# Phase 1 layer-norm slots in the fill schedule, and removal of several semaphore names in phases 0 to 2

A Trainium2 kernel in raw Bass, reviewed for correctness before it was run.

## The reference

~~~python
import numpy as np
import jax
import jax.numpy as jnp
def _softmax(x, axis=-1):
    return jax.nn.softmax(x, axis=axis)
def _gelu(x):
    return jax.nn.gelu(x, approximate=True)
def _silu(x):
    return jax.nn.silu(x)
def _sigmoid(x):
    return jax.nn.sigmoid(x)
def _layernorm(x, axis=-1, eps=1e-05):
    m = jnp.mean(x, axis=axis, keepdims=True)
    v = jnp.var(x, axis=axis, keepdims=True)
    return (x - m) / jnp.sqrt(v + eps)
def _scatter_add(tgt, idx, src, axis=0):
    return tgt.at[idx].add(src)
def _segment_sum(src, seg, n):
    return jax.ops.segment_sum(src, seg, n)
kernel_name = 'mk_hybrid_d1_jaxref_r4_d09ad8'
def setup_inputs(seed: int=0):
    np.random.seed(seed)
    _w = jnp.asarray
    def _L0_attn_a_setup():
        import jax, jax.numpy as jnp
        import numpy as np
        HEADS = 32
        key = jax.random.key(seed)
        ks = jax.random.split(key, 5)
        H = 1024
        B, S = (2, 512)
        w_scale = 1.0 / np.sqrt(H)
        return {'x': jax.random.normal(ks[0], (B, S, H), dtype=jnp.float32), 'attn_qkvw': jax.random.normal(ks[1], (H, 3 * H), dtype=jnp.float32) * w_scale, 'attn_qkvb': jax.random.normal(ks[2], (3 * H,), dtype=jnp.float32) * 0.02, 'attn_ow': jax.random.normal(ks[3], (H, H), dtype=jnp.float32) * w_scale, 'attn_ob': jax.random.normal(ks[4], (H,), dtype=jnp.float32) * 0.02}
    _L0_attn_a_in = _L0_attn_a_setup()
    def _L0_attn_b_setup():
        import jax, jax.numpy as jnp
        import numpy as np
        HDC_DIM = 1024
        N_HEADS = 4
        HEAD_DIM = HDC_DIM // N_HEADS
        def _ste_sign(w):
            alpha = jnp.mean(jnp.abs(w), axis=-1, keepdims=True)
            hard = alpha * jnp.sign(w)
            hard = jnp.where(hard == 0, alpha, hard)
            return jax.lax.stop_gradient(hard - w) + w
        key = jax.random.key(seed)
        kx, kq, kk, kv = jax.random.split(key, 4)
        B, T = (4, 512)
        x = jax.random.normal(kx, (B, T, HDC_DIM), dtype=jnp.float32)
        bv_q = jax.random.normal(kq, (N_HEADS, HEAD_DIM), dtype=jnp.float32) * 0.02
        bv_k = jax.random.normal(kk, (N_HEADS, HEAD_DIM), dtype=jnp.float32) * 0.02
        bv_v = jax.random.normal(kv, (N_HEADS, HEAD_DIM), dtype=jnp.float32) * 0.02
        return {'x': x, 'bv_q': bv_q, 'bv_k': bv_k, 'bv_v': bv_v}
    _L0_attn_b_in = _L0_attn_b_setup()
    def _L0_ffn_setup():
        import jax, jax.numpy as jnp
        import numpy as np
        IN_F = 1024
        OUT_F = 1024
        N_CLUSTERS = 64
        THRESHOLD = 0.01
        TEMPERATURE = 0.1
        BATCH, SEQ = (4, 512)
        key = jax.random.key(seed)
        k1, k2, k3, k4, k5 = jax.random.split(key, 5)
        s = 1.0 / np.sqrt(IN_F)
        return {'input': jax.random.normal(k1, (BATCH, SEQ, IN_F), dtype=jnp.float32), 'weight': jax.random.normal(k2, (OUT_F, IN_F), dtype=jnp.float32) * s, 'bias': jax.random.uniform(k3, (OUT_F,), dtype=jnp.float32, minval=-s, maxval=s), 'centroids': jax.random.normal(k4, (N_CLUSTERS, IN_F), dtype=jnp.float32) * s, 'assignments': jax.random.randint(k5, (OUT_F,), 0, N_CLUSTERS, dtype=jnp.int32)}
    _L0_ffn_in = _L0_ffn_setup()
    _d = {'L0_attn_a_x': _L0_attn_a_in['x'], 'L0_attn_a_attn_qkvw': _L0_attn_a_in['attn_qkvw'], 'L0_attn_a_attn_qkvb': _L0_attn_a_in['attn_qkvb'], 'L0_attn_a_attn_ow': _L0_attn_a_in['attn_ow'], 'L0_attn_a_attn_ob': _L0_attn_a_in['attn_ob'], 'L0_attn_b_bv_q': _L0_attn_b_in['bv_q'], 'L0_attn_b_bv_k': _L0_attn_b_in['bv_k'], 'L0_attn_b_bv_v': _L0_attn_b_in['bv_v'], 'L0_ffn_weight': _L0_ffn_in['weight'], 'L0_ffn_bias': _L0_ffn_in['bias'], 'L0_ffn_centroids': _L0_ffn_in['centroids'], 'L0_ffn_assignments': _L0_ffn_in['assignments']}
    _x0 = _d['L0_attn_a_x']
    _d['L0_attn_a_x'] = jax.random.normal(jax.random.fold_in(jax.random.key(seed), 1), (8, 512, 1024), dtype=_x0.dtype)
    del _x0
    return _d
def reference(L0_attn_a_x, L0_attn_a_attn_qkvw, L0_attn_a_attn_qkvb, L0_attn_a_attn_ow, L0_attn_a_attn_ob, L0_attn_b_bv_q, L0_attn_b_bv_k, L0_attn_b_bv_v, L0_ffn_weight, L0_ffn_bias, L0_ffn_centroids, L0_ffn_assignments):
    def _L0_attn_a_ref(x, attn_qkvw, attn_qkvb, attn_ow, attn_ob):
        import jax, jax.numpy as jnp
        import numpy as np
        HEADS = 32
        B, S, H = x.shape
        hd = H // HEADS
        scale = 1.0 / np.sqrt(hd)
        qkv = x @ attn_qkvw + attn_qkvb
        qkv = qkv.reshape(B, S, 3, HEADS, hd)
        q = jnp.transpose(qkv[:, :, 0], (0, 2, 1, 3))
        k = jnp.transpose(qkv[:, :, 1], (0, 2, 1, 3))
        v = jnp.transpose(qkv[:, :, 2], (0, 2, 1, 3))
        scores = jnp.einsum('bhqd,bhkd->bhqk', q, k) * scale
        probs = jax.nn.softmax(scores, axis=-1)
        ctx = jnp.einsum('bhqk,bhkd->bhqd', probs, v)
        ctx = jnp.transpose(ctx, (0, 2, 1, 3)).reshape(B, S, H)
        return ctx @ attn_ow + attn_ob
    def _L0_attn_b_ref(x, bv_q, bv_k, bv_v):
        import jax, jax.numpy as jnp
        import numpy as np
        HDC_DIM = 1024
        N_HEADS = 4
        HEAD_DIM = HDC_DIM // N_HEADS
        def _ste_sign(w):
            alpha = jnp.mean(jnp.abs(w), axis=-1, keepdims=True)
            hard = alpha * jnp.sign(w)
            hard = jnp.where(hard == 0, alpha, hard)
            return jax.lax.stop_gradient(hard - w) + w
        B, T, D = x.shape
        H, HD = (N_HEADS, HEAD_DIM)
        scale = HD ** (-0.5)
        q_bind = _ste_sign(bv_q)
        k_bind = _ste_sign(bv_k)
        v_bind = _ste_sign(bv_v)
        xh = x.reshape(B, T, H, HD)
        Q = xh * q_bind
        K = xh * k_bind
        V = xh * v_bind
        scores = jnp.einsum('bthd,bshd->bhts', Q, K) * scale
        causal = jnp.tril(jnp.ones((T, T), dtype=bool))
        attn = jnp.where(causal, jax.nn.sigmoid(scores * 4.0), 0.0)
        out = jnp.einsum('bhts,bshd->bthd', attn, V)
        return out.reshape(B, T, D)
    def _L0_ffn_ref(input, weight, bias, centroids, assignments):
        import jax, jax.numpy as jnp
        import numpy as np
        IN_F = 1024
        OUT_F = 1024
        N_CLUSTERS = 64
        THRESHOLD = 0.01
        TEMPERATURE = 0.1
        BATCH, SEQ = (4, 512)
        shape = input.shape
        x = input.reshape(-1, shape[-1])
        dots = jax.nn.softmax(x @ centroids.T / TEMPERATURE, axis=-1)
        hits = dots > THRESHOLD
        query_sel = jnp.any(hits, axis=1)
        cluster_sel = jnp.any(hits, axis=0)
        row_sel = cluster_sel[assignments]
        dense = x @ weight.T + bias
        out = jnp.where(query_sel[:, None] & row_sel[None, :], dense, jnp.zeros((), dense.dtype))
        return out.reshape(*shape[:-1], -1)
    x = L0_attn_a_x
    x = x + _L0_attn_a_ref(_layernorm(x, axis=-1), L0_attn_a_attn_qkvw, L0_attn_a_attn_qkvb, L0_attn_a_attn_ow, L0_attn_a_attn_ob)
    x = x + _L0_ffn_ref(_layernorm(x, axis=-1), L0_ffn_weight, L0_ffn_bias, L0_ffn_centroids, L0_ffn_assignments)
    x = x + _L0_attn_b_ref(_layernorm(x, axis=-1), L0_attn_b_bv_q, L0_attn_b_bv_k, L0_attn_b_bv_v)
    x = x + _L0_ffn_ref(_layernorm(x, axis=-1), L0_ffn_weight, L0_ffn_bias, L0_ffn_centroids, L0_ffn_assignments)
    return x
_drawn_inputs = setup_inputs
def setup_inputs(seed=0):
    import zlib
    import numpy as np
    out = dict(_drawn_inputs(seed))
    spreads = {}
    factors = {'L0_attn_b_bv_q': 64.0, 'L0_attn_b_bv_k': 64.0}
    for name, (base, spread) in spreads.items():
        noise = np.random.default_rng([zlib.crc32(name.encode()), seed]).standard_normal(out[name].shape)
        drawn = base * np.exp(spread * noise) if base else spread * noise
        out[name] = jnp.asarray(drawn.astype(out[name].dtype))
    for name, factor in factors.items():
        out[name] = (out[name] * factor).astype(out[name].dtype)
    return out
~~~

## The kernel before

This version passed the check below.

Parts that the change does not touch are left out, as marked.

~~~python
from contextlib import ExitStack
import concourse.bass as bass
from concourse import mybir
P = 128
ALU = mybir.AluOpType
ACT = mybir.ActivationFunctionType
AX = mybir.AxisListType
F32 = mybir.dt.float32
F16 = mybir.dt.float16
I32 = mybir.dt.int32
RMAX = bass.bass_isa.ReduceOp.max
HEADS_A = 32
HEADS_B = 4
LN_EPS = 1e-5
HIT = 0.01
TEMPERATURE = 0.1
EXP_MASK = 0x7F800000
EXP_TWICE = 0x7F000000
ONES_ROW = 16384.0
GH = 4
NC = 64
RING = 8
# ... lines 23 to 121 left out
def hybrid_layer(nc, x, qkvw, qkvb, ow, ob, bvq, bvk, bvv, fw, fb, cent, assign, out):
    B, S, H = x.shape
    C = H // P
    T = S // P
    HD = H // HEADS_A
    G = HEADS_A // GH
    assert HD * GH == P and S == 512 and H == 1024 and G == 8 and T == 4
    TOT = B * HEADS_A
    V1 = 2 * HD + 1
    ctx_d = nc.dram_tensor("ctx_scratch", (B * G, T, P, P), F32).ap()
    x1_d = nc.dram_tensor("x1_scratch", (B * T, P, H), F32).ap()
    x3_d = nc.dram_tensor("x3_scratch", (B * T, P, H), F32).ap()
    wT_d = nc.dram_tensor("wT_scratch", (P, 2, C, H), F16).ap()
    xT1_d = nc.dram_tensor("xT1_scratch", (B * T, P, 2, C, P), F16).ap()
    xT3_d = nc.dram_tensor("xT3_scratch", (B * T, P, 2, C, P), F16).ap()
    x_t = x.rearrange("b (t p) h -> b t p h", p=P)
    out_t = out.rearrange("b (t p) h -> (b t) p h", p=P)
    ctx_t = ctx_d.rearrange("(b g) t p d -> b g t p d", g=G)
    with ExitStack() as top:
        phase_sems = []
        def sem(name):
            phase_sems.append(nc.alloc_semaphore(name=name))
            return phase_sems[-1]
        def end_phase():
            nc.clear_and_free_semaphores(list(phase_sems))
            phase_sems.clear()
            nc.all_engine_barrier()
        def sb(stack, name, shape, dt=F32):
            return stack.enter_context(nc.sbuf_tensor(name, shape, dt))
        def ps(stack, name, shape):
            return stack.enter_context(nc.psum_tensor(name, shape, F32))
        ident = sb(top, "ident", [P, P])
        e_v = sb(top, "e_v", [P, 1])
        s_v = sb(top, "s_v", [P, 1])
        with ExitStack() as p01:
            wqk = sb(p01, "wqk", [P, 2, C, 2 * H], F16)
            wv = sb(p01, "wv", [P, 2, C, H], F16)
            bqk = sb(p01, "bqk", [P, 2 * H // P])
            exp_scale = sb(p01, "exp_scale", [P, 1])
            with ExitStack() as p0:
                stg = sb(p0, "stg", [P, C, 2 * H])
                stgv = sb(p0, "stgv", [P, C, H])
                mx = sb(p0, "mx", [P, 2, C + 1])
                bias = sb(p0, "bias", [P, 3 * H // P])
                m1 = sb(p0, "m1", [P, 2])
                m2 = sb(p0, "m2", [P, 2])
                es = sb(p0, "es", [P, 2])
                sc = sb(p0, "sc", [P, 2])
                qk_in, v_in, b_in = sem("qk_in"), sem("v_in"), sem("b_in")
                p0_max, p0_all, p0_sc, p0_hi, p0_id, p0_vs = (sem(n) for n in ("p0_max", "p0_all", "p0_sc", "p0_hi", "p0_id", "p0_vs"))
                V_LO_POOL = C // 4
                in_c = [sem(f"wc_in{c}") for c in range(C)]
                with nc.Block() as block:
                    @block.sync
                    def _(sp):
                        w_c = qkvw.rearrange("(c p) n -> c p n", p=P)
                        for c in range(C):
                            sp.dma_start(stg[:, c, :], w_c[c, :, 0:2 * H]).then_inc(in_c[c], 16)
                        for c in range(C):
                            sp.dma_start(stgv[:, c, :], w_c[c, :, 2 * H:3 * H]).then_inc(v_in, 16)
                    @block.gpsimd
                    def _(pool):
                        with nc.allow_non_contiguous_dma(reason="a small bias, one feature per partition"):
                            pool.dma_start(bias[:], qkvb.rearrange("(c p) -> p c", p=P)).then_inc(b_in, 16)
                        nc.gpsimd.memset(ident[:], 0.0).then_inc(p0_id, 1)
                        pool.wait_ge(p0_id, 1)
                        nc.gpsimd.affine_select(out=ident[:], in_=ident[:], compare_op=ALU.not_equal, fill=1.0,
                                                base=0, pattern=[[-1, P]], channel_multiplier=1).then_inc(p0_id, 1)
                        for i in range(2):
                            pool.wait_ge(p0_max, (C + 2) * (i + 1))
                            nc.gpsimd.partition_all_reduce(m2[:, i:i + 1], m1[:, i:i + 1], P, RMAX).then_inc(p0_all, 1)
                        pool.wait_ge(p0_sc, 6)
                        for c in range(V_LO_POOL):
                            pool.wait_ge(p0_hi, C + c + 1)
                            nc.gpsimd.tensor_scalar(stgv[:, c, :], stgv[:, c, :], sc[:, 1:2], None, ALU.mult).then_inc(p0_vs, 1)
                            pool.wait_ge(p0_vs, c + 1)
                            nc.gpsimd.tensor_tensor(wv[:, 1, c, :], stgv[:, c, :], wv[:, 0, c, :], ALU.subtract)
                    @block.vector
                    def _(dve):
                        def lo_qk(c):
                            dve.wait_ge(p0_hi, c + 1)
                            dve.scalar_tensor_tensor(out=wqk[:, 1, c, :], in0=stg[:, c, :], scalar=sc[:, 0:1],
                                                     in1=wqk[:, 0, c, :], op0=ALU.mult, op1=ALU.subtract)
                        for i, (w, b) in enumerate(((stg, bias[:, 0:2 * C]), (stgv, bias[:, 2 * C:3 * C]))):
                            for c in range(C):
                                if i == 0:
                                    dve.wait_ge(in_c[c], 16)
                                elif c == 0:
                                    dve.wait_ge(v_in, 16 * C)
                                dve.tensor_reduce(mx[:, i, c:c + 1], w[:, c, :], AX.X, ALU.max, apply_absolute_value=True).then_inc(p0_max, 1)
                            if i == 0:
                                dve.wait_ge(b_in, 16)
                            dve.tensor_reduce(mx[:, i, C:C + 1], b, AX.X, ALU.max, apply_absolute_value=True).then_inc(p0_max, 1)
                            dve.wait_ge(p0_max, (C + 2) * i + C + 1)
# ... lines 216 to 235 left out
                            act.wait_ge(p0_sc, 3 * (i + 1))
                            for c in range(C):
                                nc.scalar.activation(wd[:, 0, c, :], w[:, c, :], ACT.Copy, scale=sc[:, i:i + 1]).then_inc(p0_hi, 1)
            end_phase()
            with ExitStack() as p1:
                xt = sb(p1, "xt", [P, T, H])
                xnT = sb(p1, "xnT", [P, 2, C, S], F16)
                qk_hl = sb(p1, "qk_hl", [P, 2, 2, 2, S], F16)
                qs = sb(p1, "qs", [P, RING, S], F16)
                ks = sb(p1, "ks", [P, RING, S], F16)
                v_sb = sb(p1, "v_sb", [P, T, HEADS_A, V1], F16)
                vg = sb(p1, "vg", [P, 2, T, GH * V1], F16)
                e32 = sb(p1, "e32", [P, 2, 2, S])
                ehi = sb(p1, "ehi", [P, 2, T, S], F16)
                elo = sb(p1, "elo", [P, 2, T, S], F16)
                stage = sb(p1, "stage", [P, 2, 512])
                nmax = sb(p1, "nmax", [P, 2, T])
                nrow = sb(p1, "nrow", [P, 2, T, 2], F16)
                ident16 = sb(p1, "ident16", [P, P], F16)
                sums = sb(p1, "sums", [P, 2, T, V1])
                rsum = sb(p1, "rsum", [P, 2, T])
                ctx = sb(p1, "ctx", [P, 2, T, P])
                st6 = sb(p1, "st6", [P, 2, 2, 6])
                mv = sb(p1, "mv", [P, 2, 2])
                rstd = sb(p1, "rstd", [P, 2])
                mhalf = sb(p1, "mhalf", [P, 1])
                st_ps = ps(p1, "st_ps", [P, 2, 2, S])
                ring_ps = ps(p1, "ring_ps", [P, 2, S])
                ctx_ps = ps(p1, "ctx_ps", [P, 512])
                proj_ps = ps(p1, "proj_ps", [P, 512])
                ctx_v = ctx_ps[:, 0:T * V1].rearrange("p (t v) -> p t v", t=T)
                x_in = [sem(f"x_in{t}") for t in range(T)]
                stack_in = [sem(f"stack_in{r}") for r in range(RING)]
                vg_in = [sem(f"vg_in{i}") for i in range(2)]
                ctx_out = [sem(f"ctx_out{i}") for i in range(2)]
                (ring_full, ring_free, st_full, e32_done, ehi_done, elo_dve, elo_pool, pv_done, sums_done, csum_done,
                 rsum_done, ctx_done, max_done, row_hi, row_done, row_in, proj_full, proj_free, hi_done, split_done,
                 stat_done, aggr_done, var_done, rstd_done, xn_done, const_done, pool_const) = (sem(n) for n in (
                    "ring_full", "ring_free", "st_full", "e32_done", "ehi_done", "elo_dve", "elo_pool", "pv_done",
                    "sums_done", "csum_done", "rsum_done", "ctx_done", "max_done", "row_hi", "row_done", "row_in",
                    "proj_full", "proj_free", "hi_done", "split_done", "stat_done", "aggr_done",
                    "var_done", "rstd_done", "xn_done", "const_done", "pool_const"))
                def use_max(h, c):
                    return 5 * h + (c + 1 if c > 1 else c)
                def use_row(h):
                    return 5 * h + 7
                def over(r):
                    return r + 1 if isinstance(r, int) and r < 2 else r
                def unit_T(b, i):
                    return 32 * b + i
                def unit_QK(b, g, qk):
                    return 32 * b + (8 if isinstance(g, int) and g < 2 else 16) + 2 * g + qk
                def unit_V(b, i):
                    return 32 * b + 12 + i
                def live(h):
                    return not isinstance(h, int) or 0 <= h < TOT
                def leave(table, unit, k, q):
                    table.setdefault((k + q // 4, q % 4), []).insert(0, ("E",) + unit)
                    q = min(k * 4 + q + 1, 43)
                    table.setdefault((q // 4, q % 4), []).append(("S",) + unit)
                def spread(table, unit, k, quarters):
                    n = len(quarters) - 1
                    for i, q in enumerate(quarters[:-1]):
                        table.setdefault((k + q // 4, q % 4), []).append(unit + (24 * i // n, 24 * (i + 1) // n))
                    leave(table, unit, k, quarters[-1])
                def fills(gp, last_row):
                    t = {}
                    fast = [0, 1, 2, 3]
                    if gp is None:
                        for k, (g, qk) in ((3, (3, 0)), (5, (3, 1)), (7, (4, 0)), (9, (4, 1))):
                            spread(t, ("QK", 0, g, qk), k, list(range(8 if k < 9 else 7)))
                    elif gp == 2:
                        for k, qk in ((3, 0), (4, 1)):
                            spread(t, ("QK", 0, 3, qk), k, fast)
                        if not last_row:
                            for i in range(T):
                                t.setdefault((4 + i // 2, 2 * (i % 2)), []).append(("LN", i))
                                t.setdefault((4 + i // 2, 2 * (i % 2) + 1), []).append(("XN", i))
                            for i in range(2 * T):
                                t.setdefault((5 + (i + 2) // 4, (i + 2) % 4), []).append(("T", i))
                                leave(t, ("T", i), 5, i + 3)
                            for i, (g, qk) in enumerate(((-4, 0), (-4, 1), (-3, 0))):
                                spread(t, ("QK", 1, g, qk), 7, [4 * i + j for j in (4, 5, 6, 7)])
                    elif not last_row:
                        units = [("QK", 1, -5, 1)] + [("V", i) for i in range(2 * T)] + \
                                [("QK", 1, -4, 0), ("QK", 1, -4, 1)]
                        for i, u in enumerate(units):
                            q = 8 * (i // 3) + (0, 3, 6)[i % 3] - (i == 8)
                            spread(t, u, 3, [q, q + 1, q + 2])
                    return t
                def whole_phase(eng, prologue, pair):
                    prologue()
                    pair(0, 0, range(0, 3))
                    if B > 1:
                        with eng.Fori(0, B - 1) as b:
                            with eng.Fori(0, 2) as gp:
                                pair(b, gp, range(3, 11))
                            pair(b, 2, range(3, 11))
                            pair(b, 3, range(3, 11))
                    with eng.Fori(0, 2) as gp:
                        pair(B - 1, gp, range(3, 11))
                    pair(B - 1, 2, range(3, 11), True)
                    pair(B - 1, 3, range(3, 11), True)
                with nc.Block() as block:
                    @block.sync
                    def _(sp):
                        def load_x(b, t):
                            wait(sp, proj_full, unit_T(b, 2 * t + 2) - 32)
                            sp.dma_start(xt[:, t, :], x_t[b, t]).then_inc(x_in[t], 16)
                        def stacks(b, gp, o):
                            m = 8 * b + 2 * gp + o
                            if isinstance(m, int) and not m * GH < TOT:
                                return
                            bb, g = (b + 1, 2 * gp + o - G) if isinstance(gp, int) and 2 * gp + o >= G else (b, 2 * gp + o)
                            sp.wait_ge(split_done, unit_QK(bb, g, 1) + 1)
                            for i in range(GH):
                                r = (o % 2) * GH + i
# ... lines 353 to 357 left out
                        def values(b, gp, o):
# ... lines 359 to 361 left out
                            bb, g = (b + 1, 2 * gp + o - G) if isinstance(gp, int) and 2 * gp + o >= G else (b, 2 * gp + o)
                            wait_apart(sp, split_done, unit_V(bb, 2 * T))
                            wait(sp, pv_done, 2 * GH * (m - 1))
                            sp.dma_start(vg[:, o % 2].rearrange("p t (h v) -> p t h v", h=GH),
                                         v_sb[:, :, bass.ds(GH * g, GH), :]).then_inc(vg_in[o % 2], 16)
                        def context(b, gp, o):
                            m = 8 * b + 2 * gp + o
                            sp.wait_ge(ctx_done, GH * (m + 1))
                            sp.dma_start(ctx_d[m].rearrange("t p d -> p t d"), ctx[:, o]).then_inc(ctx_out[o], 16)
                        def prologue():
# ... lines 372 to 399 left out
                    def _(pe):
# ... lines 401 to 410 left out
                        def max_rows(p, k):
                            h = 8 * p + k
                            if not live(h):
                                return
                            pe.wait_ge(row_done, h + 1)
                            wait(pe, ring_free, min(use_row(h) - 2, 5 * TOT - 1) if isinstance(h, int) else use_row(h) - 2)
                            rows = ring_ps[:, use_row(k) % 2, :].bitcast(F16)
# ... lines 418 to 420 left out
                        def scores(p, k, c):
# ... lines 422 to 424 left out
                            if c == 0:
                                pe.wait_ge(row_in, h + 1)
                            if c % 2 == 0:
                                wait(pe, ehi_done, 2 * h - 1 + c // 2 if live(h - 1) else 0)
# ... lines 429 to 432 left out
                        def weighted(p, k, c):
# ... lines 434 to 436 left out
                            if c == 0:
                                wait(pe, sums_done, h)
                                if i == 0:
                                    pe.wait_ge(vg_in[par], 16 * (p + k // RING + 1))
# ... lines 441 to 452 left out
                        def qk_part(bb, g, qk, a, z):
                            if a == 0:
                                wait(pe, proj_free, unit_QK(bb, g, qk))
                                if isinstance(g, int) and g == 0 and qk == 0:
                                    pe.wait_ge(split_done, unit_T(bb, 2 * T))
                            for n in range(a, z):
                                c, (wp, xp) = n // 3, ((0, 0), (0, 1), (1, 0))[n % 3]
                                mm = pe.matmul(proj_ps[:], wqk[:, wp, c, bass.ds(H * qk + P * g, P)], xnT[:, xp, c, :],
                                               start=(n == 0), stop=(n == 23))
                            if z == 24:
                                mm.then_inc(proj_full, 1)
                        def v_part(bb, i, a, z):
                            if a == 0:
                                wait(pe, proj_free, unit_V(bb, i))
                            t, half = i // 2, i % 2
                            for n in range(a, z):
# ... lines 469 to 471 left out
                            if z == 24:
                                mm.then_inc(proj_full, 1)
                        def turn(bb, i):
                            wait(pe, proj_free, unit_T(bb, i))
                            if i % 2 == 0:
                                pe.wait_ge(xn_done, T * bb + i // 2 + 1)
# ... lines 478 to 568 left out
                    def _(dve):
# ... lines 570 to 631 left out
                        def stats(bb, t):
                            dve.wait_ge(x_in[t], 16 * (bb + 1))
                            wait(dve, xn_done, T * bb + t - 1)
                            for i in range(2):
                                dve.bn_stats(st6[:, t % 2, i, :], xt[:, t, S * i:S * i + S]).then_inc(stat_done, 1)
                            wait_apart(dve, stat_done, 2 * (T * bb + t + 1))
                            dve.bn_aggr(mv[:, t % 2], st6[:, t % 2].rearrange("p a b -> p (a b)")).then_inc(aggr_done, 1)
                        def normalise(bb, t):
                            dve.wait_ge(rstd_done, T * bb + t + 1)
                            dve.tensor_scalar(xt[:, t, :], xt[:, t, :], mv[:, t % 2, 0:1], rstd[:, t % 2:t % 2 + 1],
                                              ALU.subtract, ALU.mult).then_inc(xn_done, 1)
                        def prologue():
                            dve.memset(mhalf[:], -0.5).then_inc(const_done, 1)
                            for t in range(T):
                                stats(0, t)
                                if t:
                                    normalise(0, t - 1)
                            normalise(0, T - 1)
                            dve.memset(v_sb[:, :, :, HD:HD + 1], 1.0).then_inc(const_done, 1)
                            dve.tensor_copy(ident16[:], ident[:]).then_inc(const_done, 1)
                            for i in range(2 * T):
                                split_T(0, i)
                            for g in range(2):
                                for qk in range(2):
                                    hi_QK(0, 0, g, qk)
                            dve.memset(ks[3 * HD:3 * HD + 2], ONES_ROW).then_inc(const_done, 1)
                            for i in range(2 * T):
                                hi_V(0, i)
# ... lines 660 to 697 left out
                    def _(pool):
# ... lines 699 to 705 left out
                        def normalise(p, k):
                            h, par, i = 8 * p + k, (k // GH) % 2, k % GH
                            if not live(h):
                                return
                            pool.wait_ge(sums_done, h + 1)
                            nc.gpsimd.tensor_tensor(sums[:, k % 2, :, 0:HD], sums[:, k % 2, :, 0:HD], sums[:, k % 2, :, HD + 1:V1],
                                                    ALU.add).then_inc(csum_done, 1)
                            if i == 0:
                                wait(pool, ctx_out[par], 16 * (p + k // RING))
                            pool.wait_ge(rsum_done, h + 1)
                            pool.wait_ge(csum_done, h + 1)
                            nc.gpsimd.tensor_tensor(ctx[:, par, :, HD * i:HD * i + HD], sums[:, k % 2, :, 0:HD],
                                                    rsum[:, k % 2].unsqueeze(2).to_broadcast([P, T, HD]),
                                                    ALU.mult).then_inc(ctx_done, 1)
                        def inv_deviation(bb, t):
                            n = T * bb + t
                            wait_apart(pool, aggr_done, n + 1)
                            nc.gpsimd.tensor_scalar(rstd[:, t % 2:t % 2 + 1], mv[:, t % 2, 1:2], LN_EPS, None, ALU.add).then_inc(var_done, 1)
                            pool.wait_ge(var_done, n + 1)
                            nc.gpsimd.tensor_tensor(rstd[:, t % 2:t % 2 + 1], rstd[:, t % 2:t % 2 + 1], mhalf[:], ALU.pow).then_inc(rstd_done, 1)
                        def lo_QK(bb, gp, o, qk):
                            pool.wait_ge(hi_done, unit_QK(bb, 2 * gp + o, qk) + 1)
                            nc.gpsimd.tensor_tensor(qk_hl[:, o % 2, qk, 1, :], stage[:, qk], qk_hl[:, o % 2, qk, 0, :],
                                                    ALU.subtract).then_inc(split_done, 1)
                        def lo_V(bb, i):
                            pool.wait_ge(hi_done, unit_V(bb, i) + 1)
                            hs = slice(16 * (i % 2), 16 * (i % 2) + 16)
                            nc.gpsimd.tensor_tensor(v_sb[:, i // 2, hs, HD + 1:V1], stage[:, i % 2].rearrange("p (h d) -> p h d", d=HD),
                                                    v_sb[:, i // 2, hs, 0:HD], ALU.subtract).then_inc(split_done, 1)
                        def prologue():
                            for t in range(T):
# ... lines 737 to 760 left out
                                                lo_V(b + 1, f[2])
                        whole_phase(pool, prologue, pair)
        end_phase()
        with ExitStack() as p234:
            hit_rows = sb(p234, "hit_rows", [NC, H], F16)
            centT = sb(p234, "centT", [P, 2, C, NC], F16)
            fbias = sb(p234, "fbias", [P, H])
            hits = sb(p234, "hits", [P, 2, NC])
            ones = sb(p234, "ones", [P, P])
            qsel = sb(p234, "qsel", [P, 2, B * T])
            e_w = sb(p234, "e_w", [P, 3])
            cent_scale = sb(p234, "cent_scale", [P, 1])
            mhalf = sb(p234, "mhalf2", [P, 1])
            with ExitStack() as p2:
                stg = sb(p2, "stg2", [P, C, H])
                stgw = sb(p2, "stgw", [P, C, H])
                wo = sb(p2, "wo", [P, 2, C, H], F16)
                wT = sb(p2, "wT", [P, 2, C, H], F16)
                cst = sb(p2, "cst", [NC, H])
                asg = sb(p2, "asg", [NC, H], I32)
                asgf = sb(p2, "asgf", [NC, H])
                cid = sb(p2, "cid", [NC, 1], I32)
                cidf = sb(p2, "cidf", [NC, 1])
                mx, m1, m2, sc = (sb(p2, n, [P, 3]) for n in ("mx2", "m12", "m22", "sc2"))
                bv = sb(p2, "bv", [P, H])
                obias = sb(p2, "obias", [P, H])
                inv_o = sb(p2, "inv_o", [P, 1])
                ct = sb(p2, "ct", [P, T, H])
                xb = sb(p2, "xb", [P, T, H])
                cT = sb(p2, "cT", [P, 2, 2, C, P], F16)
                hit = HitTiles(sb, p2, "2")
                cT_ps = ps(p2, "cT_ps", [P, 2, 512])
                o_ps = ps(p2, "o_ps", [P, 2, 512])
                x_ps = ps(p2, "x_ps", [P, 2, 512])
                c_ps = ps(p2, "c_ps", [P, 512])
                (row_in2, half_max, fw_in, ct_in2, max2, all2, sc2, wo_hi, wo_lo, w_turned, w_hi, w_lo, c_turned, c_hi,
                 c_lo, misc2, inv2, cx_done, xb_done, cT_full, cT_hi, cT_lo, o_full, x1_done, id2, cid_done) = (
                    sem(n) for n in ("row_in2", "half_max", "fw_in", "ct_in2", "max2", "all2", "sc2", "wo_hi", "wo_lo",
                                     "w_turned", "w_hi", "w_lo", "c_turned", "c_hi", "c_lo", "misc2", "inv2",
                                     "cx_done", "xb_done", "cT_full", "cT_hi", "cT_lo", "o_full", "x1_done",
                                     "id2", "cid_done"))
                wT_out = sem("wT_out")
                ow_in = [sem(f"ow_in{i}") for i in range(2)]
                tile_in = [sem(f"tile_in{t}") for t in range(T)]
                store2 = [sem(f"store2_{t}") for t in range(T)]
                hs = HitSems(sem, "2")
                def steps(eng, step, first=3):
                    for n in range(-1, first):
                        step(0, n)
                    if B > 1:
                        with eng.Fori(0, B - 1) as b:
                            for k in range(first, first + T):
                                step(b, k)
                    for k in range(first, first + T):
                        step(B - 1, k)
                def tile(b, k):
                    n = T * b + k
                    return not isinstance(n, int) or 0 <= n < T * B, n
                with nc.Block() as block:
                    @block.sync
                    def _(sp):
                        for i in range(2):
                            sp.dma_start(stg[:, 4 * i:4 * i + 4], ow.rearrange("(c p) n -> p c n", p=P)[:, 4 * i:4 * i + 4]).then_inc(ow_in[i], 16)
                        sp.dma_start(cst[:], cent).then_inc(ct_in2, 16)
                        sp.dma_start(bv[:], qkvb[2 * H:3 * H].partition_broadcast(P)).then_inc(row_in2, 16)
                        sp.dma_start(obias[:], ob.partition_broadcast(P)).then_inc(row_in2, 16)
                        sp.dma_start(fbias[:], fb.partition_broadcast(P)).then_inc(row_in2, 16)
                        sp.dma_start(asg[:], assign.partition_broadcast(NC)).then_inc(row_in2, 16)
                        sp.dma_start(stgw[:], fw.rearrange("(o p) i -> p o i", p=P)).then_inc(fw_in, 16)
                        def load(b, k):
                            ok, n = tile(b, k)
                            if not ok:
                                return
                            t = k % T
                            wait(sp, store2[t], 32 * (b + k // T))
                            bb = b + k // T
                            sp.dma_start(ct[:, t].rearrange("p (g d) -> p g d", d=P),
                                         ctx_t[bb, :, t].rearrange("g p d -> p g d")).then_inc(tile_in[t], 16)
                            sp.dma_start(xb[:, t], x_t[bb, t]).then_inc(tile_in[t], 16)
                        def store(b, k):
                            ok, n = tile(b, k)
                            if not ok:
                                return
                            sp.wait_ge(x1_done, 2 * n + 2)
                            sp.dma_start(x1_d[n], ct[:, k % T]).then_inc(store2[k % T], 16)
                            sp.wait_ge(hs.lo, 2 * n + 2)
# ... lines 847 to 860 left out
                    def _(pe):
# ... lines 862 to 872 left out
                        def turn_context(b, k):
                            ok, n = tile(b, k)
                            if not ok:
                                return
                            pe.wait_ge(cx_done, n + 1)
                            if isinstance(n, int) and n == 0:
                                pe.wait_ge(w_lo, 2 * C)
                            for half in range(2):
                                wait(pe, cT_lo, 2 * n - 1 + half if not isinstance(n, int) or n > 0 else 0)
                                for c in range(4):
                                    h0 = P * (4 * half + c)
                                    mm = pe.transpose(cT_ps[:, half, P * c:P * c + P], ct[:, k % T, h0:h0 + P], ident[:])
                                mm.then_inc(cT_full, 1)
                        def project(b, k):
                            ok, n = tile(b, k)
                            if not ok:
                                return
                            pe.wait_ge(cT_lo, 2 * n + 2)
                            if isinstance(n, int) and n == 0:
                                pe.wait_ge(wo_lo, C)
                            for half in range(2):
                                wait(pe, x1_done, 2 * n - 1 + half if not isinstance(n, int) or n > 0 else 0)
                                for i in range(24):
                                    c, (xp, wp) = i // 3, ((0, 0), (0, 1), (1, 0))[i % 3]
                                    mm = pe.matmul(o_ps[:, half, :], cT[:, k % 2, xp, c, :], wo[:, wp, c, 512 * half:512 * half + 512],
                                                   start=(i == 0), stop=(i == 23))
                                mm.then_inc(o_full, 1)
                        def step(b, k):
                            turn_context(b, k + 1)
# ... lines 902 to 904 left out
                            if tile(b, k - 2)[0]:
                                hit_logits(pe, hs, hit, c_ps, centT, tile(b, k - 2)[1], k % 2)
                        pe.wait_ge(c_lo, 1)
                        steps(pe, step)
                    @block.scalar
                    def _(act):
# ... lines 911 to 922 left out
                        def hi_context(b, k):
                            ok, n = tile(b, k)
                            if not ok:
                                return
                            wait(act, o_full, 2 * n - 2)
                            for half in range(2):
                                act.wait_ge(cT_full, 2 * n + half + 1)
                                nc.scalar.activation(cT[:, k % 2, 0, 4 * half:4 * half + 4, :],
                                                     cT_ps[:, half, :].rearrange("p (c n) -> p c n", c=4), ACT.Copy).then_inc(cT_hi, 1)
                        def step(b, k):
                            hi_context(b, k + 1)
# ... lines 934 to 938 left out
                    def _(dve):
                        dve.memset(m1[:], 0.0).then_inc(misc2, 1)
                        dve.memset(mhalf[:], -0.5).then_inc(misc2, 1)
                        dve.memset(hits[:], 0.0).then_inc(misc2, 1)
                        dve.memset(ones[:], 1.0).then_inc(misc2, 1)
                        dve.wait_ge(misc2, 4)
                        for i in range(2):
                            dve.wait_ge(ow_in[i], 16)
# ... lines 947 to 951 left out
                        for c in range(C):
                            dve.wait_ge(wo_hi, c + 1)
                            dve.scalar_tensor_tensor(out=wo[:, 1, c, :], in0=stg[:, c, :], scalar=sc[:, 0:1], in1=wo[:, 0, c, :],
                                                     op0=ALU.mult, op1=ALU.subtract).then_inc(wo_lo, 1)
                        dve.tensor_tensor(inv_o[:], e_w[:, 0:1], e_v[:], ALU.mult).then_inc(inv2, 1)
                        dve.wait_ge(ct_in2, 16)
                        dve.tensor_reduce(m1[0:NC, 1:2], cst[:], AX.X, ALU.max, apply_absolute_value=True).then_inc(max2, 1)
                        dve.wait_ge(all2, 2)
                        n = scale_from_absmax(dve, m2[:, 1:2], e_w[:, 1:2], sc[:, 1:2], sc2, n)
                        dve.tensor_scalar(cent_scale[:], e_w[:, 1:2], 1.0 / TEMPERATURE, None, ALU.mult).then_inc(inv2, 1)
                        dve.wait_ge(c_hi, 1)
                        dve.scalar_tensor_tensor(out=centT[:, 1], in0=c_ps[:, 0:C * NC].rearrange("p (c n) -> p c n", c=C),
                                                 scalar=sc[:, 1:2], in1=centT[:, 0], op0=ALU.mult, op1=ALU.subtract).then_inc(c_lo, 1)
                        dve.wait_ge(row_in2, 64)
                        dve.tensor_scalar(bv[:], bv[:], s_v[:, 0:1], None, ALU.mult).then_inc(inv2, 1)
# ... lines 967 to 1035 left out
            D = H // HEADS_B
# ... lines 1037 to 1587 left out
_INS = ['L0_attn_a_x', 'L0_attn_a_attn_qkvw', 'L0_attn_a_attn_qkvb', 'L0_attn_a_attn_ow', 'L0_attn_a_attn_ob',
        'L0_attn_b_bv_q', 'L0_attn_b_bv_k', 'L0_attn_b_bv_v', 'L0_ffn_weight', 'L0_ffn_bias', 'L0_ffn_centroids',
        'L0_ffn_assignments']
def kernel(**inputs):
# ... lines 1592 to 1597 left out
    for name in _INS:
        a = _np.ascontiguousarray(inputs[name])
        arrays[f"in_{name}_dram"] = a
        args.append(nc.dram_tensor(f"in_{name}_dram", a.shape, _mybir.dt.from_np(a.dtype), kind="ExternalInput").ap())
    shape = inputs['L0_attn_a_x'].shape
    args.append(nc.dram_tensor("out_0_dram", shape, _mybir.dt.float32, kind="ExternalOutput").ap())
# ... lines 1604 to 1607 left out
~~~

## The change

The change moves the next batch row's layer-norm statistics and normalisation to other quarter slots of the attention pipeline. For even t, statistics of tile t+1 are now issued before tile t is normalised, so that Vector has work while GpSimd computes the reciprocal deviation. It puts the statistics at the head of their slots and the normalisation at the tail. It also drops four semaphores (`qk_in`, `max_done`, `pool_const`, `id2`) that the kernel has no use for.

~~~diff
--- before.py
+++ after.py
@@ -166,9 +166,9 @@
                 m1 = sb(p0, "m1", [P, 2])
                 m2 = sb(p0, "m2", [P, 2])
                 es = sb(p0, "es", [P, 2])
                 sc = sb(p0, "sc", [P, 2])
-                qk_in, v_in, b_in = sem("qk_in"), sem("v_in"), sem("b_in")
+                v_in, b_in = sem("v_in"), sem("b_in")
                 p0_max, p0_all, p0_sc, p0_hi, p0_id, p0_vs = (sem(n) for n in ("p0_max", "p0_all", "p0_sc", "p0_hi", "p0_id", "p0_vs"))
                 V_LO_POOL = C // 4
                 in_c = [sem(f"wc_in{c}") for c in range(C)]
                 with nc.Block() as block:
@@ -268,14 +268,14 @@
                 stack_in = [sem(f"stack_in{r}") for r in range(RING)]
                 vg_in = [sem(f"vg_in{i}") for i in range(2)]
                 ctx_out = [sem(f"ctx_out{i}") for i in range(2)]
                 (ring_full, ring_free, st_full, e32_done, ehi_done, elo_dve, elo_pool, pv_done, sums_done, csum_done,
-                 rsum_done, ctx_done, max_done, row_hi, row_done, row_in, proj_full, proj_free, hi_done, split_done,
-                 stat_done, aggr_done, var_done, rstd_done, xn_done, const_done, pool_const) = (sem(n) for n in (
+                 rsum_done, ctx_done, row_hi, row_done, row_in, proj_full, proj_free, hi_done, split_done,
+                 stat_done, aggr_done, var_done, rstd_done, xn_done, const_done) = (sem(n) for n in (
                     "ring_full", "ring_free", "st_full", "e32_done", "ehi_done", "elo_dve", "elo_pool", "pv_done",
-                    "sums_done", "csum_done", "rsum_done", "ctx_done", "max_done", "row_hi", "row_done", "row_in",
+                    "sums_done", "csum_done", "rsum_done", "ctx_done", "row_hi", "row_done", "row_in",
                     "proj_full", "proj_free", "hi_done", "split_done", "stat_done", "aggr_done",
-                    "var_done", "rstd_done", "xn_done", "const_done", "pool_const"))
+                    "var_done", "rstd_done", "xn_done", "const_done"))
                 def use_max(h, c):
                     return 5 * h + (c + 1 if c > 1 else c)
                 def use_row(h):
                     return 5 * h + 7
@@ -308,10 +308,10 @@
                         for k, qk in ((3, 0), (4, 1)):
                             spread(t, ("QK", 0, 3, qk), k, fast)
                         if not last_row:
                             for i in range(T):
-                                t.setdefault((4 + i // 2, 2 * (i % 2)), []).append(("LN", i))
-                                t.setdefault((4 + i // 2, 2 * (i % 2) + 1), []).append(("XN", i))
+                                t.setdefault((4 + i // 2, i % 2 + 1), []).insert(0, ("LN", i))
+                                t.setdefault((4 + i // 2, i % 2 + 2), []).append(("XN", i))
                             for i in range(2 * T):
                                 t.setdefault((5 + (i + 2) // 4, (i + 2) % 4), []).append(("T", i))
                                 leave(t, ("T", i), 5, i + 3)
                             for i, (g, qk) in enumerate(((-4, 0), (-4, 1), (-3, 0))):
@@ -793,13 +793,13 @@
                 o_ps = ps(p2, "o_ps", [P, 2, 512])
                 x_ps = ps(p2, "x_ps", [P, 2, 512])
                 c_ps = ps(p2, "c_ps", [P, 512])
                 (row_in2, half_max, fw_in, ct_in2, max2, all2, sc2, wo_hi, wo_lo, w_turned, w_hi, w_lo, c_turned, c_hi,
-                 c_lo, misc2, inv2, cx_done, xb_done, cT_full, cT_hi, cT_lo, o_full, x1_done, id2, cid_done) = (
+                 c_lo, misc2, inv2, cx_done, xb_done, cT_full, cT_hi, cT_lo, o_full, x1_done, cid_done) = (
                     sem(n) for n in ("row_in2", "half_max", "fw_in", "ct_in2", "max2", "all2", "sc2", "wo_hi", "wo_lo",
                                      "w_turned", "w_hi", "w_lo", "c_turned", "c_hi", "c_lo", "misc2", "inv2",
                                      "cx_done", "xb_done", "cT_full", "cT_hi", "cT_lo", "o_full", "x1_done",
-                                     "id2", "cid_done"))
+                                     "cid_done"))
                 wT_out = sem("wT_out")
                 ow_in = [sem(f"ow_in{i}") for i in range(2)]
                 tile_in = [sem(f"tile_in{t}") for t in range(T)]
                 store2 = [sem(f"store2_{t}") for t in range(T)]
~~~

## The check

The check is the build for the chip, then a run in the instruction-level simulator with its race detector on. The run must end, and the outputs must be finite and agree with the reference within bounds. The ways it can end:

A. it passes
B. a data race: two accesses to the same memory (SBUF, PSUM or DRAM) that nothing orders, a PSUM bank conflict among them
C. a semaphore race: a wait that different increments can meet, or an increment or clear that is not ordered with a wait and can change what the wait sees
D. deadlock or hang: instructions wait on each other for ever, whether the build finds the cycle, the simulator stops, or the run times out
E. NaN or inf turns up in an output or on the way
F. wrong values: finite, but they differ from the reference by more than the check allows
G. a read of memory that was never written or still holds another tile's data, or an access out of bounds
H. the build refuses the kernel: no space, an operand or instruction that the hardware rules do not allow, or a check of the builder such as low-precision accumulation
I. the chip stops the program with an error

## The review, before the run

**Slots with numbers.** In `fills` with `gp == 2` and `not last_row`, the old statistics slots were (4,0), (4,2), (5,0), (5,2), and the old normalisation slots were (4,1), (4,3), (5,1), (5,3). The new LN slots are (4,1), (4,2), (5,1), (5,2). The new XN slots are (4,2), (4,3), (5,2), (5,3). Slot (4,2) becomes LN1, a QK part, XN0. Slot (5,2) becomes LN3, XN2, T0. Slot (5,3) becomes E of T0, XN3, T1. On Vector the order is therefore LN0, LN1, XN0, XN1, LN2, LN3, XN2, XN3, where it used to alternate strictly.

**Double buffers st6, mv, rstd (index t % 2).** `stats` has `wait(dve, xn_done, T * bb + t - 1)` ahead of its `bn_stats`.
- LN1 needs 4·bb, meaning every tile of the previous row, so it can go ahead of XN0.
- LN2 needs 4·bb+1, which is XN0 at (4,2), earlier than (5,1).
- LN3 needs 4·bb+2, which is XN1 at (4,3), earlier than (5,2).

No wait asks for a later instruction of its own queue. Each parity is free before it is rewritten. GpSimd's write of `rstd[:, t % 2]` follows `aggr_done`, which follows that same wait.

**Read after write.** `normalise` waits `rstd_done` ≥ 4·bb+t+1. That increment follows `var_done` and `aggr_done`, so the `mv` read and the in-place write of `xt` come after both the aggregation and the statistics reads. `aggr_done` can now be one ahead of GpSimd's wait. The counts are monotone and the extra result lies in the other column. The Vector prologue already runs this overlap: `stats(0, t)` precedes `normalise(0, t - 1)`.

**Transposes.** `turn` waits `xn_done` ≥ T·bb + i//2 + 1.
- T0 at (5,2) needs XN0 at (4,2).
- T2 at (6,0) needs XN1 at (4,3).
- T4 at (6,2) needs XN2 at (5,2).
- T6 at (7,0) needs XN3 at (5,3).

All are earlier in Vector's order. The `proj_ps` unit order is unchanged, because LN and XN are not projection units. The E and S entries keep their slots.

**Loading xt.** `load_x` waits for the previous row's transposes through `proj_full`, and `stats` waits `x_in[t]` at 16·(bb+1). Neither expression changes. Each tile still gets one LN and one XN per row, so counts over the trips of `Fori(0, B - 1)` are the same. The last row still has none.

**Cross-engine cycles.** This is the place that deserves the least trust, since the `pair` bodies are not shown. XN0 at (4,2) needs GpSimd to have passed LN0 at (4,1), and GpSimd's LN0 needs Vector at (4,1). XN1 and LN1 keep (4,3) and (4,2), a pairing that already worked.

Only quarter 1 is new for LN. A hang would need Vector's main work up to (4,1) to depend on GpSimd work after LN0, or GpSimd's work before LN0 to depend on Vector work after XN0. The GpSimd code shown waits on results that come earlier in the schedule:
- `normalise` waits `sums_done` and `rsum_done` of a head.
- `lo_QK` at (4,0) waits `hi_done` of the unit whose E entry is at (3,3).

Nothing visible closes such a cycle. The slot lag between LN and XN remains one quarter.

**Removed names.** The phase 1 tuple now has 25 targets and 25 strings. The phase 2 tuple also has 25 and 25. No visible line uses `qk_in`, `max_done`, `pool_const` or `id2`: phase 0 loads use `in_c` and `v_in`, and the transposes shown use the shared `ident`. A use in an omitted line would be a NameError at build. `end_phase` clears whatever `sem` appended, so nothing dangles.

**Numerics, shapes, space.** No operand, dtype, tile or bank changes. The arithmetic per tile is identical.

Chances: A 0.84, B 0.03, C 0.02, D 0.06, E 0.005, F 0.01, G 0.01, H 0.02, I 0.005.

Forecast: A

## The result

The version passed the check.

## Which parts matter

Each of these was run through the same check:

- the change without its part at lines 170 to 170 (from `qk_in, v_in, b_in = sem("qk_in"), sem("v_in"), sem("b_in")`) of the kernel before: passed the check
- the change without its part at lines 272 to 277 (from `rsum_done, ctx_done, max_done, row_hi, row_done, row_in, proj_full, pr`) of the kernel before: passed the check
- the change without its part at lines 312 to 313 (from `t.setdefault((4 + i // 2, 2 * (i % 2)), []).append(("LN", i))`) of the kernel before: passed the check

## Why

The riskiest part is the new order on Vector. In the new slots, LN0 is at (4,1) and XN0 at (4,2). LN1 is put at the head of (4,2) by `insert(0, ("LN", i))`, and XN1 is at (4,3). Tiles 2 and 3 repeat this one index later. Vector therefore sees LN0, LN1, XN0, XN1, LN2, LN3, XN2, XN3, where it used to alternate.

**Why Vector does not wait on itself.** `stats` has `wait(dve, xn_done, T * bb + t - 1)` ahead of its `bn_stats`.
- LN1 asks for 4·bb, which the previous row supplies in full, so it may precede XN0.
- LN2 asks for 4·bb+1, which is XN0.
- LN3 asks for 4·bb+2, which is XN1.

Each producer stands earlier in Vector's order. The `- 1` is what makes room. With `T * bb + t`, LN1 would ask for XN0, which now stands behind it in the same queue, and Vector could not pass it. The old alternating slots would have tolerated that bound, but the prologue, which calls `stats(0, t)` before `normalise(0, t - 1)`, would have stopped on it under either schedule. A schedule that put LN2 ahead of XN0 would stop in the same way. Neither slip was run.

**Why two columns are enough.** `st6`, `mv` and `rstd` are indexed by `t % 2`, so at most two tiles may be between statistics and normalisation. The same wait enforces this. LN2 rewrites column 0 only after XN0 has incremented `xn_done`. GpSimd rewrites `rstd` column 0 only after tile 2's `aggr_done`, which follows that wait. A bound one lower, with LN2 ahead of XN0, would overwrite `mv`, and could let GpSimd overwrite `rstd`, before XN0 had read them (not run). The Vector prologue already overlapped the two steps this way: `stats(0, t)` comes before `normalise(0, t - 1)`.

**Why the normalisation reads the right scalars.** `normalise` waits `rstd_done` at T·bb+t+1. GpSimd raises that after `var_done`, which follows `aggr_done`. The counts are monotone, so LN1's `aggr_done` arriving early cannot confuse tile 0.

**Why the transposes are unaffected.** `turn` waits `pe.wait_ge(xn_done, T * bb + i // 2 + 1)`. T0 (5,2), T2 (6,0), T4 (6,2) and T6 (7,0) need XN0 (4,2), XN1 (4,3), XN2 (5,2) and XN3 (5,3), all earlier in the slot table (T0 follows XN2 in (5,2), after XN0's slot). The LN and XN entries are not `proj_ps` units, so the counts in `unit_T`, `unit_QK` and `unit_V` stand.

**Removed names.** Both long edited tuples, in phases 1 and 2, have 25 targets and 25 strings. One target left without its string would have failed when the tuple was unpacked. Since the kernel built, no executed line needed `qk_in`, `max_done`, `pool_const` or `id2`. `end_phase` clears only what `sem` appended.

**What the runs decide.** The full change passed. So did the change without the phase 0 name removal, without the phase 1 name removal, and without the slot move. The old and new slots are therefore both valid, and neither of those two removals is needed by the other parts. The phase 2 removal was not left out on its own.

**What is not settled.** The bodies of `pair`, `wait` and `wait_apart` are left out. The absence of a cycle between Vector and GpSimd around the new slots therefore rests on the run, not on lines that can be read. No timing is shown, so whether the overlap saves time is open.

## On a chip

Nothing shown ran on a chip. The Trainium skill's VectorE page, "VectorE: DVE Perf Modes", says that program order alone does not make a result visible to the next Vector instruction; here `stat_done`, `aggr_done` and `rstd_done` stand between producer and reader. The body of `wait_apart` and the real timing of the overlap remain open.

## The review in hindsight

The forecast was right. The deciding step was putting numbers into `wait(dve, xn_done, T * bb + t - 1)` for each tile and comparing them with the expanded slot order. That showed LN1 free to pass XN0, while LN2 and LN3 ask only for XN0 and XN1, which come earlier. Noticing that the prologue already ran the same overlap was good support.

One step was looser than it reads: "XN1 and LN1 keep (4,3) and (4,2), a pairing that already worked." The slot keys are the same, but `insert(0, ...)` moved LN1 within (4,2), ahead of the QK part and ahead of XN0. The earlier passing run had XN0 ahead of LN1 in Vector's order, so it did not vouch for the new order. The separate wait arithmetic did that work for Vector's own queue.

The review left the cross-engine cycle open and gave it a small share under D, which was fair with the `pair` bodies left out.

## What to carry to other kernels

When a schedule lets one stage run a step ahead of another, expand the table into the exact per-engine order, including the effect of `insert(0)` against `append`. Put numbers into each wait for each tile: the wait must be loose enough that its producer is never behind it in the same queue, and tight enough to protect the number of buffers. When semaphore names are removed from a long tuple, count targets against strings and search for every use.
